# A change to a kernel

A Trainium2 kernel in Tile for eight cores. Each change is traced through the code before it is run; then its result is given, and at the end why.

## The inputs

From the reference program:

~~~python
kernel_name = 'mk_sandwich_d1_jaxref_r8_baf5f8'
~~~

The reference program's inputs, by name, type and shape, before any split over the cores:

~~~text
L0_attn_x: bfloat16 [4, 1024, 128]
L0_attn_w_qkv: bfloat16 [384, 128]
L0_attn_w_out: bfloat16 [128, 128]
L0_attn_sorf_signs: bfloat16 [16, 4, 3, 64]
L0_attn_sorf_scales: bfloat16 [16, 4, 64]
L0_ffn_gate_w: bfloat16 [8, 128]
L0_ffn_gate_b: bfloat16 [8]
L0_ffn_w1: bfloat16 [8, 128, 512]
L0_ffn_b1: bfloat16 [8, 512]
L0_ffn_w2: bfloat16 [8, 512, 128]
L0_ffn_b2: bfloat16 [8, 128]
~~~

## The kernel

This version passes the check below. Parts that the changes do not touch are left out, as marked.

~~~python
import numpy as np
import ml_dtypes
import concourse.bass as bass
import concourse.tile as tile
from concourse import mybir
from concourse.libnrt import (
    PhysicalAddress,
    get_dma_mask_from_physical,
    logical_to_physical_core_id,
)
F32 = mybir.dt.float32
BF16 = mybir.dt.bfloat16
ACT = mybir.ActivationFunctionType
OP = mybir.AluOpType
AX = mybir.AxisListType
POOL = mybir.EngineType.Pool
NT = 512
NJ = 4
NH = 16
HD = 8
NM = 32
NE = 8
def input_shard_spec():
    return {"L0_attn_x": (("core_a", "core_b"), "hbm", None)}
def _hadamard(n):
    h = np.array([[1.0]])
    while h.shape[0] < n:
        h = np.block([[h, h], [h, -h]])
    return h
def _consts():
    packs = []
    for group in (_const_a(), _const_b()):
        cols, parts, off = {}, [], 0
        for name, arr in group:
            full = np.zeros((128, arr.shape[1]), np.float32)
            full[: arr.shape[0]] = arr
            cols[name] = (off, arr.shape[1], arr.shape[0])
            off += arr.shape[1]
            parts.append(full)
        packs.append((cols, np.concatenate(parts, axis=1).astype(ml_dtypes.bfloat16)))
    return packs
def _const_a():
    return [("ident", np.eye(128)), ("center", np.eye(128) - 1.0 / 128)]
def _const_b():
    h64 = _hadamard(64)
    e16 = np.zeros((NH, 128))
    e16[np.arange(128) // HD, np.arange(128)] = 1.0
    hmask = np.zeros((128, NH))
    hmask[np.arange(128), np.arange(128) // HD] = 1.0
    smask = np.zeros((128, 4, 9))
    for p in range(128):
        smask[p, p // NM, :] = 1.0
    return [
        ("e16", e16),
        ("h64", h64),
        ("h8rep", np.tile(h64[:, :HD], (1, NH))),
        ("hmask", hmask),
        ("hmaskS", hmask / 4096.0),
        ("smask", np.tile(smask.reshape(128, 36), (1, 4))),
    ]
def _rope():
    freqs = 10000.0 ** (-np.arange(0, HD, 2, dtype=np.float64) / HD)
    out = np.zeros((2, 128, 2, NT), np.float32)
    j, p = np.meshgrid(np.arange(NJ), np.arange(128), indexing="ij")
    sign = np.where(np.arange(128) % 2 == 0, -1.0, 1.0)[:, None]
    for half in range(2):
        pos = np.maximum(half * NT + 4 * p.ravel() + j.ravel() - 1, 0)
        d = np.arange(128) % HD
        ang = freqs[d // 2][:, None] * pos[None, :]
        out[half, :, 0] = np.cos(ang)
        out[half, :, 1] = sign * np.sin(ang)
    return out.reshape(2, 128, 2 * NT).astype(ml_dtypes.bfloat16)
def _route(arm, rank):
    base = arm.logical - arm.logical % 8
    src = arm.pa.phys
    dst = logical_to_physical_core_id(base + rank, arm.node_id_4, trn_type="TRN2")
    pa = PhysicalAddress.from_phys(dst)
    return pa.pnc, pa.rid, get_dma_mask_from_physical(src, dst)
STAGES = (
# ... lines 80 to 83 left out
def kernel(tc, ins, outs):
# ... lines 85 to 91 left out
    zrow_d = nc.inline_tensor(np.zeros((1, NE * 512), ml_dtypes.bfloat16), name="zrow")
# ... lines 93 to 100 left out
    ):
        def sb(shape, dt, name):
            return sp.tile(shape, dt, name=name)
        def ps(shape, dt=F32, name="b"):
            return pp.tile(shape, dt, name=name, tag="b")
        srx = wp.tile([128, 2, 144], BF16, name="srx")
        gbuf = [wp.tile([128, 8, 256], BF16, name=f"gbuf{h}") for h in range(2)]
        with tc.collective(
            replica_groups=[list(range(8))], shared_outs=[srx[:], gbuf[0][:], gbuf[1][:]], sems=3
        ) as cc:
            wkv = wp.tile([128, 2, 128], BF16, name="wkv")
# ... lines 112 to 114 left out
            cstA = wp.tile([128, packA.shape[1]], BF16, name="cstA")
            nc.sync.dma_start(out=cstA[:], in_=packA_d[:, :])
            x_sb = wp.tile([128, NJ, 128], BF16, name="x_sb")
# ... lines 118 to 121 left out
            cstB = wp.tile([128, packB.shape[1]], BF16, name="cstB")
            nc.scalar.dma_start(out=cstB[:], in_=packB_d[:, :])
            sg = wp.tile([NH, 192], BF16, name="sg")
# ... lines 125 to 128 left out
            gx = wp.tile([128, NM], BF16, name="gx")
# ... lines 130 to 133 left out
            s1b = wp.tile([128, 1], BF16, name="s1b")
# ... lines 135 to 137 left out
            wq = wp.tile([128, 128], BF16, name="wq")
            nc.gpsimd.dma_start(out=wq[:], in_=ins["L0_attn_w_qkv"][0:128, :])
            half = nc.sync.partition_id() % 2
            rope = wp.tile([128, 2, NT], BF16, name="rope")
# ... lines 142 to 145 left out
            wo = wp.tile([128, 128], BF16, name="wo")
            nc.sync.dma_start(out=wo[:], in_=ins["L0_attn_w_out"][:, :])
            gw = wp.tile([NE, 128], BF16, name="gw")
            nc.sync.dma_start(out=gw[:], in_=ins["L0_ffn_gate_w"][:, :])
            gbc = wp.tile([NE, 1], BF16, name="gbc")
            nc.sync.dma_start(out=gbc[:], in_=ins["L0_ffn_gate_b"].rearrange("(e o) -> e o", o=1))
            b2r = wp.tile([NE, 128], BF16, name="b2r")
            nc.sync.dma_start(out=b2r[:], in_=ins["L0_ffn_b2"][:, :])
            wl = wp.tile([128, NE, 512], BF16, name="wl")
            w1 = [wp.tile([128, 2, 512], BF16, name=f"w1_{i}") for i in range(4)]
            w2 = [wp.tile([128, 2, 4, 128], BF16, name=f"w2_{i}") for i in range(4)]
            for i in range(4):
                e2 = slice(2 * i, 2 * i + 2)
                nc.sync.dma_start(
                    out=w1[i][0:127], in_=ins["L0_ffn_w1"][e2, 0:127, :].rearrange("e d h -> d e h")
                )
                nc.sync.dma_start(out=w1[i][127:128], in_=ins["L0_ffn_b1"][e2, :].unsqueeze(0))
                if i == 0:
                    nc.sync.dma_start(
                        out=wl[0:127],
                        in_=ins["L0_ffn_w1"][:, 127:128, :].rearrange("e o h -> o e h").broadcast_to([127, NE, 512]),
                    )
                    nc.sync.dma_start(
                        out=wl[127:128], in_=zrow_d[:, :].rearrange("o (e h) -> o e h", e=NE)
                    )
            for i in range(4):
                nc.sync.dma_start(
                    out=w2[i][:],
                    in_=ins["L0_ffn_w2"][2 * i : 2 * i + 2].rearrange("e (p b) o -> p e b o", b=4),
                )
            def fold(e):
                w = w1[e // 2][:, e % 2, :]
                nc.gpsimd.tensor_tensor(w, w, wl[:, e, :], op=OP.subtract)
            def C(name):
                tile_, cols = (cstA, colsA) if name in colsA else (cstB, colsB)
                o, n, r = cols[name]
                return tile_[0:r, o : o + n]
            ident = C("ident")
            zero = sb([128, NT], BF16, "zero")
            nc.vector.memset(zero[:], 0.0)
            def spin(n):
                pz = ps([128, NT])
                for _ in range(n):
                    nc.tensor.matmul(pz[:], lhsT=zero[:, 0:128], rhs=zero[:], start=True, stop=True)
            spin(6)
            warm = sb([128, 1], F32, "warm")
            nc.vector.memset(warm[:], 0.0)
# ... lines 193 to 197 left out
            def rstd(var, n, name):
                ve = sb([128, n], F32, name + "_ve")
                nc.vector.tensor_scalar(ve[:], var, 1e-5, None, op0=OP.add)
                r = sb([128, n], F32, name)
                nc.gpsimd.tensor_tensor(r[:], ve[:], mhalf[:, 0:n], op=OP.pow)
                return r
# ... lines 204 to 209 left out
            for j in range(NJ):
                nc.tensor.transpose(px[:, j, :], x_sb[:, j, :], ident)
            def swapped(out, w):
                wp_ = w.rearrange("p (i two) -> p i two", two=2)
                op_ = out.rearrange("p (i two) -> p i two", two=2)
                for two in range(2):
                    nc.tensor.matmul(
                        op_[:, :, two], lhsT=C("center"), rhs=wp_[:, :, 1 - two], start=True, stop=True
                    )
# ... lines 219 to 226 left out
            xT = sb([128, NJ, 128], BF16, "xT")
# ... lines 228 to 232 left out
            wch = sb([128, 256], BF16, "wch")
# ... lines 234 to 250 left out
            r2 = sb([128, NJ], F32, "r2")
            nc.gpsimd.tensor_tensor(r2[:], r1[:], r1[:], op=OP.mult)
            dg = sb([128, NJ, 128], BF16, "dg")
            nc.gpsimd.tensor_tensor(
                dg[:],
                ident.unsqueeze(1).broadcast_to([128, NJ, 128]),
                r1[:].unsqueeze(2).broadcast_to([128, NJ, 128]),
                op=OP.mult,
            )
            psg = ps([64, 2, 128])
            for t in range(2):
                nc.tensor.matmul(
                    psg[:, t, :], lhsT=sg[:, 64 * (t + 1) : 64 * (t + 2)], rhs=C("e16"), start=True, stop=True
                )
            a1 = sb([64, 128], BF16, "a1")
            nc.vector.tensor_tensor(a1[:], psg[:, 0, :], C("h8rep"), op=OP.mult)
            s3x = sb([64, 128], F32, "s3x")
            nc.scalar.copy(s3x[:], psg[:, 1, :])
            def rotate(out, src, h):
                c = slice(256 * h, 256 * h + 256)
                nc.vector.tensor_tensor(out[:], src[:], rope[:, :, c], op=OP.mult)
            pk_ = [ps([128, 2, 256]) for _ in range(2)]
            kt = [sb([128, 2, 256], BF16, f"kt{h}") for h in range(2)]
            for h in range(2):
                c = slice(256 * h, 256 * h + 256)
                nc.tensor.matmul(pk_[h][:, 0, :], lhsT=wch[:, 0:128], rhs=xTf[:, c], start=True, stop=True)
                nc.tensor.matmul(pk_[h][:, 1, :], lhsT=wsw[:], rhs=xTf[:, c], start=True, stop=True)
            pb = ps([64, 128])
            nc.tensor.matmul(pb[:], lhsT=C("h64"), rhs=a1[:], start=True, stop=True)
            a2 = sb([64, 128], BF16, "a2")
            rotate(kt[0], pk_[0], 0)
            nc.vector.tensor_tensor(a2[:], pb[:], s3x[:], op=OP.mult)
            wcl = sb([128, 256], BF16, "wcl")
            nc.vector.tensor_tensor(wcl[:], pc[:], wch[:], op=OP.subtract)
            pcm = ps([128, NH, NM])
            nc.tensor.matmul(
                pcm[:], lhsT=a2[:], rhs=C("h64")[:, 0:NM].unsqueeze(1).broadcast_to([64, NH, NM]), start=True, stop=True
            )
            wbd = sb([128, NH, NM], BF16, "wbd")
            nc.vector.tensor_tensor(wbd[:], pcm[:], gm[:], op=OP.mult)
            wbdf = wbd[:].rearrange("p h m -> p (h m)")
            rotate(kt[1], pk_[1], 1)
            pkv = [ps([128, 2, 256]) for _ in range(2)]
            ksq = sb([128, NJ, 128], F32, "ksq")
            for jj in range(2):
                for i in range(2):
                    j = 2 * jj + i
                    nc.tensor.matmul(pkv[jj][:, i, :], lhsT=xT[:, j, :], rhs=wch[:], start=True, stop=False)
                    nc.tensor.matmul(pkv[jj][:, i, :], lhsT=xT[:, j, :], rhs=wcl[:], start=False, stop=True)
                nc.scalar.activation(ksq[:, 2 * jj : 2 * jj + 2, :], pkv[jj][:, :, 0:128], ACT.Square)
            xc = sb([128, NJ, 128], F32, "xc")
            nc.gpsimd.tensor_tensor(
                xc[:], x_sb[:], mv[:, :, 0:1].broadcast_to([128, NJ, 128]), op=OP.subtract
            )
            ptq = ps([128, 128], BF16)
            nc.tensor.transpose(ptq[:], wq[:], ident)
            wqT = sb([128, 128], BF16, "wqT")
            nc.scalar.copy(wqT[:], ptq[:])
            kphi = sb([128, NJ, NT], BF16, "kphi")
            nraw = sb([128, NJ, NH], F32, "nraw")
            enk = sb([128, NJ, NH], F32, "enk")
            wv = sb([128, NJ, NH], F32, "wv")
            vext = sb([128, NJ, NH, 9], F32, "vext")
            vhi = sb([128, NJ, 144], BF16, "vhi")
            vlo = sb([128, NJ, 144], BF16, "vlo")
            vf = vext[:].rearrange("p j h c -> p j (h c)")
            def norm_half(jj):
                sl = slice(2 * jj, 2 * jj + 2)
                nc.vector.tensor_reduce(
                    nraw[:, sl, :],
                    ksq[:, sl, :].rearrange("p j (h d) -> p j h d", d=HD),
                    axis=AX.X,
                    op=OP.add,
                )
                nc.vector.tensor_tensor(
                    nraw[:, sl, :], nraw[:, sl, :], r2[:, sl].unsqueeze(2).broadcast_to([128, 2, NH]), op=OP.mult
                )
                nc.scalar.activation(enk[:, sl, :], nraw[:, sl, :], ACT.Exp, scale=-0.5)
                nc.gpsimd.tensor_copy(vext[:, sl, :, 8], enk[:, sl, :])
            def value_half(jj):
                sl = slice(2 * jj, 2 * jj + 2)
                nc.vector.tensor_tensor(
                    wv[:, sl, :], enk[:, sl, :], r1[:, sl].unsqueeze(2).broadcast_to([128, 2, NH]), op=OP.mult
                )
                nc.vector.tensor_tensor(
                    vext[:, sl, :, 0:8],
                    pkv[jj][:, :, 128:256].rearrange("p j (h d) -> p j h d", d=HD),
                    wv[:, sl, :].unsqueeze(3).broadcast_to([128, 2, NH, HD]),
                    op=OP.mult,
                )
                nc.gpsimd.tensor_copy(vhi[:, sl, :], vf[:, sl, :])
            def value_lo(jj):
                sl = slice(2 * jj, 2 * jj + 2)
                nc.vector.tensor_tensor(vlo[:, sl, :], vf[:, sl, :], vhi[:, sl, :], op=OP.subtract)
            def kfeat(j):
                pk = ps([128, NT])
                c = slice(128 * (j % 2), 128 * (j % 2) + 128)
                for n in range(2):
                    nc.tensor.matmul(
                        pk[:], lhsT=kt[j // 2][:, n, c], rhs=wbdf, start=(n == 0), stop=(n == 1)
                    )
                nc.scalar.activation(kphi[:, j, :], pk[:], ACT.Exp, scale=r1[:, j : j + 1])
            pxn = ps([128, NJ, 128])
            for j in range(NJ):
                nc.tensor.matmul(pxn[:, j, :], lhsT=x_sb[:, j, :], rhs=dg[:, j, :], start=True, stop=True)
            kfeat(0)
            norm_half(0)
            kfeat(1)
            norm_half(1)
            value_half(0)
            xnT = sb([128, NT], BF16, "xnT")
            nc.scalar.copy(xnT[:], pxn[:].rearrange("p j t -> p (j t)"))
            kfeat(2)
            pqw = ps([128, 2, 128])
            nc.tensor.matmul(pqw[:, 0, :], lhsT=C("center"), rhs=wqT[:], start=True, stop=True)
            swapped(pqw[:, 1, :], wqT[:])
            wqh = sb([128, 2, 128], BF16, "wqh")
            nc.scalar.copy(wqh[:], pqw[:])
            kfeat(3)
            value_half(1)
            value_lo(0)
            value_lo(1)
            pq, qt, qsq = [], [], []
            for h in range(2):
                pq.append(ps([128, 2, 256]))
                qt.append(sb([128, 2, 256], BF16, f"qt{h}"))
                qsq.append(sb([128, 256], BF16, f"qsq{h}"))
                for n in range(2):
                    nc.tensor.matmul(
                        pq[h][:, n, :], lhsT=wqh[:, n, :], rhs=xnT[:, 256 * h : 256 * h + 256], start=True, stop=True
                    )
            rotate(qt[0], pq[0], 0)
            pS = ps([128, 4, 36])
            def smat(j):
                for hb in range(4):
                    for n, vv in enumerate((vhi, vlo)):
                        nc.tensor.matmul(
                            pS[:, hb, :],
                            lhsT=kphi[:, j, hb * 128 : (hb + 1) * 128],
                            rhs=vv[:, j, hb * 36 : (hb + 1) * 36],
                            start=(j == 0 and hb == 0 and n == 0),
                            stop=(j == NJ - 1 and hb == 3 and n == 1),
                        )
            for j in range(NJ):
                smat(j)
            sloc = sb([128, 144], F32, "sloc")
            nc.vector.tensor_tensor(sloc[:], pS[:].rearrange("p a b -> p (a b)"), C("smask"), op=OP.mult)
            sme = sb([128, 2, 144], BF16, "sme")
            nc.vector.tensor_copy(sme[:, 0, :], sloc[:])
            nc.vector.tensor_tensor(sme[:, 1, :], sloc[:], sme[:, 0, :], op=OP.subtract)
            rotate(qt[1], pq[1], 1)
            for arm in tc.SwitchCoreId([POOL], n=128):
                pid_, rid_, mask_ = _route(arm, (arm.logical % 8) ^ 1)
                cc.remote_dma(
                    srx[:], sme[:], remote_sem=cc.sems[0], pid=pid_, routing_id=rid_, dma_engine_mask=mask_
                )
                cc.wait_inc(cc.sems[0], bin(mask_).count("1"), acquire=[srx[:]])
            H = range(2)
            qphi = sb([128, 4, NT], BF16, "qphi")
            po = [None, None]
            def qfeat(h):
                c = slice(256 * h, 256 * h + 256)
                for g in range(2):
                    pk = ps([128, 2, 256])
                    for q in range(2):
                        hb = 2 * g + q
                        for n in range(2):
                            nc.tensor.matmul(
                                pk[:, q, :], lhsT=wbdf[:, hb * 128 : (hb + 1) * 128], rhs=qt[h][:, n, :],
                                start=(q == 0 and n == 0), stop=(q == 1 and n == 1),
                            )
                    nc.scalar.activation(qphi[:, 2 * g : 2 * g + 2, c], pk[:], ACT.Exp)
            def omat(h, src, first):
                for hb in range(4):
                    for i in range(2):
                        j = 2 * h + i
                        for n in range(2):
                            nc.tensor.matmul(
                                po[h][:, i, hb * 4 : hb * 4 + 4, :],
                                lhsT=qphi[:, hb, j * 128 : (j + 1) * 128],
                                rhs=src[:, n, hb * 36 : (hb + 1) * 36],
                                start=(first and n == 0 and i == 0 and hb == 0),
                                stop=(not first and n == 1 and i == 1 and hb == 3),
                            )
            pwo = ps([128, 128], BF16)
            nc.tensor.transpose(pwo[:], wo[:], ident)
            gwf = sb([NE, 128], F32, "gwf")
            nc.gpsimd.tensor_tensor(
                gwf[:], gw[:], gw[:, 127:128].broadcast_to([NE, 128]), op=OP.subtract
            )
            nc.gpsimd.tensor_copy(gwf[:, 127:128], gbc[:])
            qfeat(0)
            woT = sb([128, 128], F32, "woT")
            nc.scalar.copy(woT[:], pwo[:])
            pn = ps([128, 2, 2, NH])
            eq = sb([128, NJ, NH], F32, "eq")
            def qnorm(h):
                nc.scalar.activation(qsq[h][:], pq[h][:, 0, :], ACT.Square)
                for i in range(2):
                    nc.tensor.matmul(
                        pn[:, h, i, :], lhsT=qsq[h][:, i * 128 : (i + 1) * 128], rhs=C("hmask"), start=True, stop=True
                    )
                nc.vector.tensor_scalar(
                    eq[:, 2 * h : 2 * h + 2, :], pn[:, h], 174.0, 2.0 * float(np.log(32e-6)), op0=OP.min, op1=OP.add
                )
                nc.scalar.activation(eq[:, 2 * h : 2 * h + 2, :], eq[:, 2 * h : 2 * h + 2, :], ACT.Exp, scale=0.5)
            qnorm(0)
            po[0] = ps([128, 2, NH, 9])
            omat(0, sme, True)
            omat(0, srx, False)
            qfeat(1)
            qnorm(1)
            po[1] = ps([128, 2, NH, 9])
            omat(1, sme, True)
            omat(1, srx, False)
            pgw = ps([128, NE])
            nc.tensor.transpose(pgw[:], gwf[:], identf[0:NE, 0:NE])
            gwT = sb([128, NE], F32, "gwT")
            nc.scalar.copy(gwT[:], pgw[:])
            nhi = sb([128, NT], BF16, "nhi")
            x1 = [sb([128, 2, 128], F32, f"x1_{h}") for h in H]
            x1c = [sb([128, 2, 128], F32, f"x1c_{h}") for h in H]
            gate = [sb([128, 2, NE], F32, f"gate{h}") for h in H]
            acc = [sb([128, 2, 128], F32, f"acc{h}") for h in H]
            nf = [sb([128, 256], F32, f"nf{h}") for h in H]
            n1 = [sb([128, 2, 128], F32, f"n1_{h}") for h in H]
            for h in H:
                nc.gpsimd.memset(n1[h][:, :, 127:128], 1.0)
            for e in range(4):
                fold(e)
            osb = [sb([128, 2, 128], F32, f"osb{h}") for h in H]
            rec = [sb([128, 2, NH], F32, f"rec{h}") for h in H]
            oT = [sb([128, 2, 128], F32, f"oT{h}") for h in H]
            lg = [sb([128, 2, NE], F32, f"lg{h}") for h in H]
            ex = [sb([128, 2, NE], F32, f"ex{h}") for h in H]
            zs = [sb([128, 2], F32, f"zs{h}") for h in H]
            pnt, pat, pot, plg = {}, {}, {}, {}
            m2, ra, m3, r3 = {}, {}, {}, {}
            def stats(src, name):
                s_ = sb([128, 2, 6], F32, name + "_s")
                m_ = sb([128, 2, 2], F32, name + "_m")
                for i in range(2):
                    nc.vector.bn_stats(s_[:, i, :], src[:, i, :])
                for i in range(2):
                    nc.vector.bn_aggr(m_[:, i, :], s_[:, i, :])
                return m_
            def heads_out(h):
                sl = slice(2 * h, 2 * h + 2)
                nc.vector.tensor_tensor(rec[h][:], po[h][:, :, :, 8], eq[:, sl, :], op=OP.max)
                nc.vector.reciprocal(rec[h][:], rec[h][:])
                nc.vector.tensor_tensor(
                    osb[h][:].rearrange("p j (h d) -> p j h d", d=HD),
                    po[h][:, :, :, 0:8],
                    rec[h][:].unsqueeze(3).broadcast_to([128, 2, NH, HD]),
                    op=OP.mult,
                )
                pot[h] = ps([128, 2, 128])
                for i in range(2):
                    nc.tensor.transpose(pot[h][:, i, :], osb[h][:, i, :], identf[:])
                nc.scalar.copy(oT[h][:], pot[h][:])
            def project_out(h):
                pat[h] = ps([128, 2, 128])
                for i in range(2):
                    nc.tensor.matmul(pat[h][:, i, :], lhsT=oT[h][:, i, :], rhs=woT[:], start=True, stop=True)
            mr = [sb([128, 2], F32, f"mr{h}") for h in H]
            cov = [sb([128, 2], F32, f"cov{h}") for h in H]
            uv = [sb([128, 2], F32, f"uv{h}") for h in H]
            ln1s = [sb([128, 2, 6], F32, f"ln1s{h}") for h in H]
            ccj = sb([128, 2, 128], F32, "ccj")
            def ln1_bn(h, i):
                nc.vector.bn_stats(ln1s[h][:, i, :], pat[h][:, i, :])
            def ln1(h):
                m2[h] = sb([128, 2, 2], F32, f"m2_{h}")
                for i in range(2):
                    nc.vector.bn_aggr(m2[h][:, i, :], ln1s[h][:, i, :])
                ve = sb([128, 2], F32, f"ve{h}")
                nc.vector.tensor_scalar(ve[:], m2[h][:, :, 1], 1e-5, None, op0=OP.add)
                ra[h] = sb([128, 2], F32, f"ra{h}")
                nc.gpsimd.tensor_tensor(ra[h][:], ve[:], mhalf[:, 0:2], op=OP.pow)
                nc.vector.reciprocal(uv[h][:], ve[:])
                nc.vector.tensor_tensor_reduce(
                    out=ccj[:, 0, :], in0=pat[h][:, 0, :], in1=xc[:, 2 * h, :], scale=1.0 / 64, scalar=0.0,
                    op0=OP.mult, op1=OP.add, accum_out=cov[h][:, 0:1],
                )
                nc.vector.tensor_tensor(uv[h][:], uv[h][:], m2[h][:, :, 1], op=OP.mult)
                nc.vector.tensor_tensor_reduce(
                    out=ccj[:, 1, :], in0=pat[h][:, 1, :], in1=xc[:, 2 * h + 1, :], scale=1.0 / 64, scalar=0.0,
                    op0=OP.mult, op1=OP.add, accum_out=cov[h][:, 1:2],
                )
                nc.vector.tensor_tensor(uv[h][:], uv[h][:], vxe[:, 2 * h : 2 * h + 2], op=OP.add)
            def ln2(h):
                w = sb([128, 2], F32, f"w{h}")
                for i in range(2):
                    nc.vector.scalar_tensor_tensor(
                        w[:, i : i + 1], cov[h][:, i : i + 1], ra[h][:, i : i + 1], uv[h][:, i : i + 1],
                        op0=OP.mult, op1=OP.add,
                    )
                r3[h] = sb([128, 2], F32, f"r3{h}")
                nc.gpsimd.tensor_tensor(r3[h][:], w[:], mhalf[:, 0:2], op=OP.pow)
                for i in range(2):
                    nc.vector.scalar_tensor_tensor(
                        x1[h][:, i, :], pat[h][:, i, :], ra[h][:, i : i + 1], xc[:, 2 * h + i, :],
                        op0=OP.mult, op1=OP.add,
                    )
                nc.vector.tensor_tensor(mr[h][:], m2[h][:, :, 0], ra[h][:], op=OP.mult)
            def normed(h):
                pnt[h] = ps([128, 256])
                for i in range(2):
                    nc.vector.tensor_scalar(
                        n1[h][:, i, 0:127], x1[h][:, i, 0:127], mr[h][:, i : i + 1], r3[h][:, i : i + 1],
                        op0=OP.subtract, op1=OP.mult,
                    )
                    nc.tensor.transpose(pnt[h][:, i * 128 : (i + 1) * 128], n1[h][:, i, :], identf[:])
            def nhi_copy(h):
                nc.scalar.copy(nhi[:, 256 * h : 256 * h + 256], pnt[h][:])
            def residual(h):
                sl = slice(2 * h, 2 * h + 2)
                dm = sb([128, 2], F32, f"dm{h}")
                nc.gpsimd.tensor_tensor(dm[:], mv[:, sl, 0], mr[h][:], op=OP.subtract)
                nc.gpsimd.tensor_tensor(
                    x1c[h][:], x1[h][:], dm[:].unsqueeze(2).broadcast_to([128, 2, 128]), op=OP.add
                )
            def nf_copy(h):
                nc.vector.tensor_copy(nf[h][:], pnt[h][:])
            def logits(h):
                plg[h] = ps([128, 2, NE])
                for i in range(2):
                    nc.tensor.matmul(
                        plg[h][:, i, :], lhsT=nf[h][:, i * 128 : (i + 1) * 128], rhs=gwT[:], start=True, stop=True
                    )
            def top2(h):
                nc.vector.tensor_copy(lg[h][:], plg[h][:])
                mx = sb([128, 2, 8], F32, f"mx{h}")
                for i in range(2):
                    nc.vector.max(mx[:, i, :], lg[h][:, i, :])
                nc.vector.tensor_tensor(
                    ex[h][:], lg[h][:], mx[:, :, 0:1].broadcast_to([128, 2, NE]), op=OP.subtract
                )
                nc.scalar.activation(ex[h][:], ex[h][:], ACT.Exp)
                nc.vector.tensor_tensor(
                    gate[h][:], lg[h][:], mx[:, :, 1:2].broadcast_to([128, 2, NE]), op=OP.is_ge
                )
            def gates(h):
                nc.vector.tensor_reduce(zs[h][:], ex[h][:], axis=AX.X, op=OP.add)
                nc.vector.tensor_tensor(gate[h][:], gate[h][:], ex[h][:], op=OP.mult)
                nc.vector.reciprocal(zs[h][:], zs[h][:])
                nc.vector.tensor_tensor(
                    gate[h][:], gate[h][:], zs[h][:].unsqueeze(2).broadcast_to([128, 2, NE]), op=OP.mult
                )
            pgt, gT, py0 = {}, {}, {}
            def bias_a(h):
                gb16 = sb([128, 2, NE], BF16, f"gateb{h}")
                nc.gpsimd.tensor_copy(gb16[:], gate[h][:])
                pgt[h] = ps([NE, 2, 128], BF16)
                for i in range(2):
                    nc.tensor.transpose(pgt[h][:, i, :], gb16[:, i, :], ident)
                gT[h] = sb([NE, 2, 128], BF16, f"gT{h}")
                nc.scalar.copy(gT[h][:], pgt[h][:])
            def bias_b(h):
                py0[h] = ps([128, 2, 128])
                for i in range(2):
                    nc.tensor.matmul(py0[h][:, i, :], lhsT=gT[h][:, i, :], rhs=b2r[:], start=True, stop=True)
                nc.vector.tensor_tensor(acc[h][:], acc[h][:], py0[h][:], op=OP.add)
            def l1_mm(e, j0, nj):
                w1v = w1[e // 2][:, e % 2, :].rearrange("d (p b) -> d b p", b=4)
                n = nj * 128
                per = NT // n
                phs = []
                for g in range(4 // per):
                    ph = ps([128, per, n])
                    for q in range(per):
                        nc.tensor.matmul(
                            ph[:, q, :], lhsT=w1v[:, g * per + q, :], rhs=nhi[:, j0 * 128 : j0 * 128 + n],
                            start=True, stop=True,
                        )
                    phs.append(ph)
                return phs
            def l1_ht(e, j0, nj):
                return hp.tile([128, 4, nj * 128], BF16, name="ht", tag=f"ht{nj}", bufs=3)
            def l1_ev(e, nj, phs, ht, g, engine):
                per = NT // (nj * 128)
                dst = ht[:, g * per : (g + 1) * per, :]
                if engine is nc.scalar:
                    nc.scalar.activation(dst, phs[g][:], ACT.Relu)
                else:
                    nc.vector.tensor_scalar(dst, phs[g][:], 0.0, None, op0=OP.max)
            def layer2(e, j0, nj, ht):
                py = ps([128, nj, 128])
                for i in range(nj):
                    for b in range(4):
                        nc.tensor.matmul(
                            py[:, i, :],
                            lhsT=ht[:, b, i * 128 : (i + 1) * 128],
                            rhs=w2[e // 2][:, e % 2, b, :],
                            start=(b == 0),
                            stop=(b == 3),
                        )
                return py
            def combine(e, j0, nj, py, shared):
                h, k = j0 // 2, j0 % 2
                if shared:
                    dst = acc[h] if e == 0 else hp.tile([128, 2, 128], F32, name="tmp", tag="tmp", bufs=3)
                    nc.vector.tensor_tensor(
                        dst[:], py[:], gate[h][:, :, e : e + 1].broadcast_to([128, 2, 128]), op=OP.mult
                    )
                    if e:
                        nc.gpsimd.tensor_tensor(acc[h][:], acc[h][:], dst[:], op=OP.add)
                    return
                for i in range(nj):
                    nc.vector.scalar_tensor_tensor(
                        acc[h][:, k + i, :], py[:, i, :], gate[h][:, k + i, e : e + 1], acc[h][:, k + i, :],
                        op0=OP.mult, op1=OP.add,
                    )
            ov = out_d.rearrange("c l e -> (c l) e").rearrange("(r p j) e -> p r j e", r=8, j=NJ)
            m4, r4 = {}, {}
            xo = [sb([128, 2, 128], BF16, f"xo{h}") for h in H]
            def stats_row(h, i):
                s_ = sb([128, 6], F32, f"ln3s{h}{i}")
                m_ = sb([128, 2], F32, f"ln3m{h}{i}")
                nc.vector.bn_stats(s_[:], acc[h][:, i, :])
                nc.vector.bn_aggr(m_[:], s_[:])
                ve = sb([128, 1], F32, f"ln3v{h}{i}")
                nc.vector.tensor_scalar(ve[:], m_[:, 1:2], 1e-5, None, op0=OP.add)
                r_ = sb([128, 1], F32, f"ln3r{h}{i}")
                nc.gpsimd.tensor_tensor(r_[:], ve[:], mhalf[:, 0:1], op=OP.pow)
                nc.vector.tensor_scalar(acc[h][:, i, :], acc[h][:, i, :], m_[:, 0:1], None, op0=OP.subtract)
                return r_
            def norm_row(h, i, r_):
                nc.vector.scalar_tensor_tensor(
                    xo[h][:, i, :], acc[h][:, i, :], r_[:], x1c[h][:, i, :], op0=OP.mult, op1=OP.add
                )
            def final_stats(h):
                m4[h] = stats(acc[h], f"ln3_{h}")
                r4[h] = rstd(m4[h][:, :, 1], 2, f"r4{h}")
            def final_norm(h):
                engine = nc.gpsimd
                engine.tensor_tensor(
                    acc[h][:], acc[h][:], m4[h][:, :, 0:1].broadcast_to([128, 2, 128]), op=OP.subtract
                )
                engine.tensor_tensor(
                    acc[h][:], acc[h][:], r4[h][:].unsqueeze(2).broadcast_to([128, 2, 128]), op=OP.mult
                )
                engine.tensor_tensor(xo[h][:], acc[h][:], x1c[h][:], op=OP.add)
            def final_send(h):
                for arm in tc.SwitchCoreId([POOL, mybir.EngineType.SP], n=128):
                    me = arm.logical % 8
                    pid_, rid_, mask_ = _route(arm, 0)
                    cc.remote_dma(
                        gbuf[h][:, me, :],
                        xo[h][:].rearrange("p j e -> p (j e)"),
                        remote_sem=cc.sems[1 + h],
                        pid=pid_,
                        routing_id=rid_,
                        dma_engine_mask=mask_,
                    )
                    if me == 0:
                        tot = 0
                        base = arm.logical - me
                        d0 = arm.pa.phys
                        for r in range(8):
                            s = logical_to_physical_core_id(base + r, arm.node_id_4, trn_type="TRN2")
                            tot += bin(get_dma_mask_from_physical(s, d0)).count("1")
                        cc.wait_inc(cc.sems[1 + h], tot, acquire=[gbuf[h][:]])
                        nc.sync.dma_start(
                            out=ov[:, :, 2 * h : 2 * h + 2, :],
                            in_=gbuf[h][:].rearrange("p r (j e) -> p r j e", e=128),
                        )
            N = len(STAGES)
            hts, phs = [None] * N, [None] * N
            def first(s):
                phs[s] = l1_mm(*STAGES[s])
                hts[s] = l1_ht(*STAGES[s])
            def evac(s, engines):
                for g, engine in enumerate(engines):
                    l1_ev(STAGES[s][0], STAGES[s][2], phs[s], hts[s], g, engine)
            A, V = nc.scalar, nc.vector
            heads_out(0)
            project_out(0)
            heads_out(1)
            project_out(1)
            spin(11)
            for i in range(2):
                ln1_bn(0, i)
            ln1(0)
            ln2(0)
            ln1_bn(1, 0)
            normed(0)
            nhi_copy(0)
            ln1_bn(1, 1)
            ln1(1)
            first(0)
            evac(0, (A, A))
            nf_copy(0)
            first(1)
            logits(0)
            ln2(1)
            top2(0)
            evac(1, (A, A))
            residual(0)
            for e in range(4, NE):
                fold(e)
            gates(0)
            normed(1)
            nhi_copy(1)
            for s in range(N):
                py = layer2(*STAGES[s], hts[s])
                if s + 2 < N:
                    first(s + 2)
                combine(*STAGES[s], py, s < 12)
                if s + 2 < N:
                    if s + 2 < 8:
                        evac(s + 2, (A, A))
                    elif STAGES[s + 2][2] == 2:
                        evac(s + 2, (A, V if s % 2 else A))
                    else:
                        evac(s + 2, (A if s % 2 else V,))
                if s == 0:
                    nf_copy(1)
                    logits(1)
                    top2(1)
                    gates(1)
                    residual(1)
                if s == 2:
                    bias_a(0)
                    bias_b(0)
                if s == 7:
                    bias_a(1)
                    final_stats(0)
                    final_norm(0)
                if s == 8:
                    final_send(0)
                if s == 9:
                    bias_b(1)
                if s == N - 3:
                    ra2 = stats_row(1, 0)
                if s == N - 2:
                    norm_row(1, 0, ra2)
            rb2 = stats_row(1, 1)
            norm_row(1, 1, rb2)
            final_send(1)
~~~

## The check

Each version is built for the chip and then run in the instruction-level simulator with its race detector on. The run must end, and the outputs must be finite and agree with the reference within bounds. A version can fail by a data race, a semaphore race, a deadlock, NaN or inf, wrong values, a read of memory that it has not written, or a refusal by the build. The simulator fills memory that was never written with NaN and refuses most reads of bytes that still belong to an earlier tile. Tile gives a tile its slot at its first write; tiles of one tag take their slots in the order in which the code first writes them, while other ready work may be reordered; a deadlock over slots is found when the kernel is built.

## Change 1, to the kernel above

~~~diff
--- before.py
+++ after.py
@@ -162,11 +162,13 @@
                 nc.sync.dma_start(out=w1[i][127:128], in_=ins["L0_ffn_b1"][e2, :].unsqueeze(0))
                 if i == 0:
                     nc.sync.dma_start(
-                        out=wl[0:127],
-                        in_=ins["L0_ffn_w1"][:, 127:128, :].rearrange("e o h -> o e h").broadcast_to([127, NE, 512]),
-                    )
+                        out=wl[127:128], in_=zrow_d[:, :].rearrange("o (e h) -> o e h", e=NE)
+                    )
+                if i % 2 == 0:
+                    e4 = slice(2 * i, 2 * i + 4)
                     nc.sync.dma_start(
-                        out=wl[127:128], in_=zrow_d[:, :].rearrange("o (e h) -> o e h", e=NE)
+                        out=wl[0:127, e4, :],
+                        in_=ins["L0_ffn_w1"][e4, 127:128, :].rearrange("e o h -> o e h").broadcast_to([127, 4, 512]),
                     )
             for i in range(4):
                 nc.sync.dma_start(
@@ -269,23 +271,27 @@
             def rotate(out, src, h):
                 c = slice(256 * h, 256 * h + 256)
                 nc.vector.tensor_tensor(out[:], src[:], rope[:, :, c], op=OP.mult)
+            pb = ps([64, 128])
+            nc.tensor.matmul(pb[:], lhsT=C("h64"), rhs=a1[:], start=True, stop=True)
+            wcl = sb([128, 256], BF16, "wcl")
+            nc.vector.tensor_tensor(wcl[:], pc[:], wch[:], op=OP.subtract)
+            a2 = sb([64, 128], BF16, "a2")
+            nc.vector.tensor_tensor(a2[:], pb[:], s3x[:], op=OP.mult)
             pk_ = [ps([128, 2, 256]) for _ in range(2)]
             kt = [sb([128, 2, 256], BF16, f"kt{h}") for h in range(2)]
             for h in range(2):
                 c = slice(256 * h, 256 * h + 256)
                 nc.tensor.matmul(pk_[h][:, 0, :], lhsT=wch[:, 0:128], rhs=xTf[:, c], start=True, stop=True)
                 nc.tensor.matmul(pk_[h][:, 1, :], lhsT=wsw[:], rhs=xTf[:, c], start=True, stop=True)
-            pb = ps([64, 128])
-            nc.tensor.matmul(pb[:], lhsT=C("h64"), rhs=a1[:], start=True, stop=True)
-            a2 = sb([64, 128], BF16, "a2")
-            rotate(kt[0], pk_[0], 0)
-            nc.vector.tensor_tensor(a2[:], pb[:], s3x[:], op=OP.mult)
-            wcl = sb([128, 256], BF16, "wcl")
-            nc.vector.tensor_tensor(wcl[:], pc[:], wch[:], op=OP.subtract)
             pcm = ps([128, NH, NM])
             nc.tensor.matmul(
                 pcm[:], lhsT=a2[:], rhs=C("h64")[:, 0:NM].unsqueeze(1).broadcast_to([64, NH, NM]), start=True, stop=True
             )
+            ptq = ps([128, 128], BF16)
+            nc.tensor.transpose(ptq[:], wq[:], ident)
+            wqT = sb([128, 128], BF16, "wqT")
+            nc.scalar.copy(wqT[:], ptq[:])
+            rotate(kt[0], pk_[0], 0)
             wbd = sb([128, NH, NM], BF16, "wbd")
             nc.vector.tensor_tensor(wbd[:], pcm[:], gm[:], op=OP.mult)
             wbdf = wbd[:].rearrange("p h m -> p (h m)")
@@ -293,19 +299,17 @@
             pkv = [ps([128, 2, 256]) for _ in range(2)]
             ksq = sb([128, NJ, 128], F32, "ksq")
             for jj in range(2):
-                for i in range(2):
-                    j = 2 * jj + i
-                    nc.tensor.matmul(pkv[jj][:, i, :], lhsT=xT[:, j, :], rhs=wch[:], start=True, stop=False)
-                    nc.tensor.matmul(pkv[jj][:, i, :], lhsT=xT[:, j, :], rhs=wcl[:], start=False, stop=True)
+                for n, ww in enumerate((wch, wcl)):
+                    for i in range(2):
+                        nc.tensor.matmul(
+                            pkv[jj][:, i, :], lhsT=xT[:, 2 * jj + i, :], rhs=ww[:],
+                            start=(n == 0 and i == 0), stop=(n == 1 and i == 1),
+                        )
                 nc.scalar.activation(ksq[:, 2 * jj : 2 * jj + 2, :], pkv[jj][:, :, 0:128], ACT.Square)
             xc = sb([128, NJ, 128], F32, "xc")
             nc.gpsimd.tensor_tensor(
                 xc[:], x_sb[:], mv[:, :, 0:1].broadcast_to([128, NJ, 128]), op=OP.subtract
             )
-            ptq = ps([128, 128], BF16)
-            nc.tensor.transpose(ptq[:], wq[:], ident)
-            wqT = sb([128, 128], BF16, "wqT")
-            nc.scalar.copy(wqT[:], ptq[:])
             kphi = sb([128, NJ, NT], BF16, "kphi")
             nraw = sb([128, NJ, NH], F32, "nraw")
             enk = sb([128, NJ, NH], F32, "enk")
@@ -350,26 +354,29 @@
                         pk[:], lhsT=kt[j // 2][:, n, c], rhs=wbdf, start=(n == 0), stop=(n == 1)
                     )
                 nc.scalar.activation(kphi[:, j, :], pk[:], ACT.Exp, scale=r1[:, j : j + 1])
+            kfeat(0)
+            pqw = ps([128, 2, 128])
+            nc.tensor.matmul(pqw[:, 0, :], lhsT=C("center"), rhs=wqT[:], start=True, stop=True)
+            swapped(pqw[:, 1, :], wqT[:])
+            norm_half(0)
+            kfeat(1)
             pxn = ps([128, NJ, 128])
             for j in range(NJ):
                 nc.tensor.matmul(pxn[:, j, :], lhsT=x_sb[:, j, :], rhs=dg[:, j, :], start=True, stop=True)
-            kfeat(0)
-            norm_half(0)
-            kfeat(1)
             norm_half(1)
             value_half(0)
-            xnT = sb([128, NT], BF16, "xnT")
-            nc.scalar.copy(xnT[:], pxn[:].rearrange("p j t -> p (j t)"))
             kfeat(2)
-            pqw = ps([128, 2, 128])
-            nc.tensor.matmul(pqw[:, 0, :], lhsT=C("center"), rhs=wqT[:], start=True, stop=True)
-            swapped(pqw[:, 1, :], wqT[:])
-            wqh = sb([128, 2, 128], BF16, "wqh")
-            nc.scalar.copy(wqh[:], pqw[:])
-            kfeat(3)
             value_half(1)
             value_lo(0)
             value_lo(1)
+            wqh = sb([128, 2, 128], BF16, "wqh")
+            nc.scalar.copy(wqh[:], pqw[:])
+            xnT = sb([128, NT], BF16, "xnT")
+            nc.scalar.copy(xnT[:], pxn[:].rearrange("p j t -> p (j t)"))
+            kfeat(3)
+            pwo = ps([128, 128], BF16)
+            nc.tensor.transpose(pwo[:], wo[:], ident)
+            woT = sb([128, 128], F32, "woT")
             pq, qt, qsq = [], [], []
             for h in range(2):
                 pq.append(ps([128, 2, 256]))
@@ -393,12 +400,14 @@
                         )
             for j in range(NJ):
                 smat(j)
+            sme = sb([128, 2, 144], BF16, "sme")
             sloc = sb([128, 144], F32, "sloc")
-            nc.vector.tensor_tensor(sloc[:], pS[:].rearrange("p a b -> p (a b)"), C("smask"), op=OP.mult)
-            sme = sb([128, 2, 144], BF16, "sme")
-            nc.vector.tensor_copy(sme[:, 0, :], sloc[:])
+            pSf = pS[:].rearrange("p a b -> p (a b)")
+            nc.vector.tensor_tensor(sme[:, 0, :], pSf, C("smask"), op=OP.mult)
+            nc.vector.tensor_tensor(sloc[:], pSf, C("smask"), op=OP.mult)
             nc.vector.tensor_tensor(sme[:, 1, :], sloc[:], sme[:, 0, :], op=OP.subtract)
-            rotate(qt[1], pq[1], 1)
+            for e in range(2):
+                fold(e)
             for arm in tc.SwitchCoreId([POOL], n=128):
                 pid_, rid_, mask_ = _route(arm, (arm.logical % 8) ^ 1)
                 cc.remote_dma(
@@ -432,20 +441,14 @@
                                 start=(first and n == 0 and i == 0 and hb == 0),
                                 stop=(not first and n == 1 and i == 1 and hb == 3),
                             )
-            pwo = ps([128, 128], BF16)
-            nc.tensor.transpose(pwo[:], wo[:], ident)
             gwf = sb([NE, 128], F32, "gwf")
             nc.gpsimd.tensor_tensor(
                 gwf[:], gw[:], gw[:, 127:128].broadcast_to([NE, 128]), op=OP.subtract
             )
             nc.gpsimd.tensor_copy(gwf[:, 127:128], gbc[:])
-            qfeat(0)
-            woT = sb([128, 128], F32, "woT")
-            nc.scalar.copy(woT[:], pwo[:])
             pn = ps([128, 2, 2, NH])
             eq = sb([128, NJ, NH], F32, "eq")
             def qnorm(h):
-                nc.scalar.activation(qsq[h][:], pq[h][:, 0, :], ACT.Square)
                 for i in range(2):
                     nc.tensor.matmul(
                         pn[:, h, i, :], lhsT=qsq[h][:, i * 128 : (i + 1) * 128], rhs=C("hmask"), start=True, stop=True
@@ -454,15 +457,16 @@
                     eq[:, 2 * h : 2 * h + 2, :], pn[:, h], 174.0, 2.0 * float(np.log(32e-6)), op0=OP.min, op1=OP.add
                 )
                 nc.scalar.activation(eq[:, 2 * h : 2 * h + 2, :], eq[:, 2 * h : 2 * h + 2, :], ACT.Exp, scale=0.5)
+            nc.scalar.copy(woT[:], pwo[:])
+            nc.scalar.activation(qsq[0][:], pq[0][:, 0, :], ACT.Square)
+            qfeat(0)
             qnorm(0)
+            rotate(qt[1], pq[1], 1)
+            nc.scalar.activation(qsq[1][:], pq[1][:, 0, :], ACT.Square)
             po[0] = ps([128, 2, NH, 9])
             omat(0, sme, True)
+            qfeat(1)
             omat(0, srx, False)
-            qfeat(1)
-            qnorm(1)
-            po[1] = ps([128, 2, NH, 9])
-            omat(1, sme, True)
-            omat(1, srx, False)
             pgw = ps([128, NE])
             nc.tensor.transpose(pgw[:], gwf[:], identf[0:NE, 0:NE])
             gwT = sb([128, NE], F32, "gwT")
@@ -476,7 +480,7 @@
             n1 = [sb([128, 2, 128], F32, f"n1_{h}") for h in H]
             for h in H:
                 nc.gpsimd.memset(n1[h][:, :, 127:128], 1.0)
-            for e in range(4):
+            for e in range(2, NE):
                 fold(e)
             osb = [sb([128, 2, 128], F32, f"osb{h}") for h in H]
             rec = [sb([128, 2, NH], F32, f"rec{h}") for h in H]
@@ -504,9 +508,11 @@
                     rec[h][:].unsqueeze(3).broadcast_to([128, 2, NH, HD]),
                     op=OP.mult,
                 )
+            def heads_t(h):
                 pot[h] = ps([128, 2, 128])
                 for i in range(2):
                     nc.tensor.transpose(pot[h][:, i, :], osb[h][:, i, :], identf[:])
+            def heads_c(h):
                 nc.scalar.copy(oT[h][:], pot[h][:])
             def project_out(h):
                 pat[h] = ps([128, 2, 128])
@@ -597,15 +603,15 @@
                 nc.vector.tensor_tensor(
                     gate[h][:], gate[h][:], zs[h][:].unsqueeze(2).broadcast_to([128, 2, NE]), op=OP.mult
                 )
+                nc.vector.tensor_copy(gb16[h][:], gate[h][:])
             pgt, gT, py0 = {}, {}, {}
+            gb16 = [sb([128, 2, NE], BF16, f"gateb{h}") for h in H]
             def bias_a(h):
-                gb16 = sb([128, 2, NE], BF16, f"gateb{h}")
-                nc.gpsimd.tensor_copy(gb16[:], gate[h][:])
                 pgt[h] = ps([NE, 2, 128], BF16)
                 for i in range(2):
-                    nc.tensor.transpose(pgt[h][:, i, :], gb16[:, i, :], ident)
+                    nc.tensor.transpose(pgt[h][:, i, :], gb16[h][:, i, :], ident)
                 gT[h] = sb([NE, 2, 128], BF16, f"gT{h}")
-                nc.scalar.copy(gT[h][:], pgt[h][:])
+                nc.vector.tensor_copy(gT[h][:], pgt[h][:])
             def bias_b(h):
                 py0[h] = ps([128, 2, 128])
                 for i in range(2):
@@ -626,7 +632,7 @@
                     phs.append(ph)
                 return phs
             def l1_ht(e, j0, nj):
-                return hp.tile([128, 4, nj * 128], BF16, name="ht", tag=f"ht{nj}", bufs=3)
+                return hp.tile([128, 4, nj * 128], BF16, name="ht", tag=f"ht{nj}", bufs=4)
             def l1_ev(e, nj, phs, ht, g, engine):
                 per = NT // (nj * 128)
                 dst = ht[:, g * per : (g + 1) * per, :]
@@ -718,69 +724,84 @@
             N = len(STAGES)
             hts, phs = [None] * N, [None] * N
             def first(s):
-                phs[s] = l1_mm(*STAGES[s])
-                hts[s] = l1_ht(*STAGES[s])
+                if phs[s] is None:
+                    phs[s] = l1_mm(*STAGES[s])
+                    hts[s] = l1_ht(*STAGES[s])
             def evac(s, engines):
                 for g, engine in enumerate(engines):
                     l1_ev(STAGES[s][0], STAGES[s][2], phs[s], hts[s], g, engine)
             A, V = nc.scalar, nc.vector
+            def out_matrix(h):
+                po[h] = ps([128, 2, NH, 9])
+                omat(h, sme, True)
+                omat(h, srx, False)
             heads_out(0)
+            spin(3)
+            heads_t(0)
+            heads_c(0)
+            qnorm(1)
+            out_matrix(1)
             project_out(0)
-            heads_out(1)
-            project_out(1)
-            spin(11)
+            spin(10)
             for i in range(2):
                 ln1_bn(0, i)
             ln1(0)
             ln2(0)
-            ln1_bn(1, 0)
             normed(0)
             nhi_copy(0)
-            ln1_bn(1, 1)
-            ln1(1)
+            heads_out(1)
             first(0)
             evac(0, (A, A))
             nf_copy(0)
+            heads_t(1)
+            heads_c(1)
             first(1)
             logits(0)
-            ln2(1)
+            evac(1, (A, A))
             top2(0)
-            evac(1, (A, A))
+            gates(0)
+            project_out(1)
             residual(0)
-            for e in range(4, NE):
-                fold(e)
-            gates(0)
-            normed(1)
-            nhi_copy(1)
             for s in range(N):
                 py = layer2(*STAGES[s], hts[s])
                 if s + 2 < N:
                     first(s + 2)
-                combine(*STAGES[s], py, s < 12)
-                if s + 2 < N:
-                    if s + 2 < 8:
-                        evac(s + 2, (A, A))
-                    elif STAGES[s + 2][2] == 2:
-                        evac(s + 2, (A, V if s % 2 else A))
+                combine(*STAGES[s], py, s < 8)
+                for t in [s + 2] if s + 2 < N else []:
+                    if t >= 12:
+                        evac(t, (A,))
                     else:
-                        evac(s + 2, (A if s % 2 else V,))
+                        evac(t, (A, V if t > 6 and t % 2 else A))
                 if s == 0:
+                    ln1_bn(1, 0)
+                    ln1_bn(1, 1)
+                    ln1(1)
+                if s == 1:
+                    ln2(1)
+                if s == 2:
+                    normed(1)
+                    nhi_copy(1)
+                    residual(1)
+                if s == 3:
                     nf_copy(1)
                     logits(1)
+                if s == 4:
                     top2(1)
+                if s == 5:
                     gates(1)
-                    residual(1)
-                if s == 2:
+                if s == 3:
                     bias_a(0)
+                if s == 6:
                     bias_b(0)
                 if s == 7:
                     bias_a(1)
+                if s == 8:
                     final_stats(0)
                     final_norm(0)
-                if s == 8:
-                    final_send(0)
                 if s == 9:
                     bias_b(1)
+                if s == 10:
+                    final_send(0)
                 if s == N - 3:
                     ra2 = stats_row(1, 0)
                 if s == N - 2:
~~~

### Trace

1. Hunks in order.
- `wl`: the broadcast is split into two DMAs with `e4`; the `zrow_d` row goes first.
- `pb`, `wcl`, `a2` move before `pk_`; `ptq`/`wqT` move up before `rotate(kt[0], ...)`. All PSUM tiles share tag "b".
- `pkv`: one start and one stop per bank instead of two groups.
- `kfeat`, `pqw`, `pxn`, `wqh`, `xnT` and `pwo` are reordered.
- `sme` is written straight from `pSf`; folds 0 and 1 come before the send.
- `qsq` squares, `woT`, `qfeat(1)` and `rotate(qt[1])` are reordered. `po[1]` goes into `out_matrix`, and `qnorm(1)` moves later.
- Folds become `range(2, NE)`; `heads_out` splits off `heads_t` and `heads_c`.
- `gb16` is filled in `gates`; `gT` is copied by VectorE; `ht` gets `bufs=4`.
- Schedule: `first` gets a guard, `combine` gets `s < 8` instead of `s < 12`, evacuation engines change, and half 1's work is spread over s = 0 to 5. `final_stats(0)` goes to s = 8 and `final_send(0)` to s = 10.

2. Does `wl` get all its bytes? At i = 0, `e4` is 0:4; at i = 2 it is 4:8. Rows 0:127 are covered for eight experts, and row 127 by `zrow_d`. Folds 0 and 1 run first and folds 2 to 7 later, so each expert is folded exactly once. The old `range(4, NE)` loop is removed. This closes.

3. Do the early moves read unwritten names? `pb` reads `a1`, written just above. `a2` reads `pb` and `s3x`. `wcl` reads `pc` and `wch`, which come from the left-out part, and the old code read them a few lines later. `ptq` reads `wq`, loaded by the GpSimd DMA. Every writer precedes its reader.

4. Does the `pkv` group still sum correctly? For jj = 0 the order is (wch,i0,start), (wch,i1), (wcl,i0), (wcl,i1,stop). The Trainium skill's PSUM page says that a start clears the bits over the whole 2 KiB bank, and that a matmul without it overwrites where the bit is clear and adds where it is set. The tile is 2*256*4 = 2048 bytes, one bank. So i1 overwrites with `wch`, and both `wcl` products then add. The values are the same as before.

5. Are slots of tag "b" over-held? The pool's `bufs` is left out; PSUM has eight banks. Around `kfeat`, the tiles held are `pkv[0]`, `pkv[1]`, `pqw`, `pxn` and a `pk` or two, so about six. At `pS` they are `pwo`, `pq[0]`, `pq[1]` and `pS`. Around `out_matrix(1)` they are `pn`, `po[0]`, a spin tile, `pot[0]` and `po[1]`. At `first(1)` they are `pot[1]`, two `ph`, and earlier tiles whose readers precede. In the loop they are `pat[1]` (until `ln2(1)` at s = 1), `py`, two or three `ph`, and in some stages `pnt[1]`, `plg[1]`, a `pgt` or a `py0`. No count passes eight with a reader stuck behind the allocation; no cycle shows.

6. Does `sme` hold the right pair? `sme[:, 0, :]` is the masked `pSf` rounded to BF16, `sloc` is the same product in F32, and `sme[:, 1, :]` is their difference. Each instruction has one PSUM input and one SBUF input. Legal and equal.

7. Attention order: `qsq[1]` is squared before `qnorm(1)`, which writes `eq[:, 2:4]`; `heads_out(1)` comes after. `qt[1]` is rotated before `qfeat(1)`, and `out_matrix(1)` follows both. `heads_c(0)` precedes `project_out(0)`, and `heads_c(1)` precedes `project_out(1)`. `srx` is still awaited by `wait_inc` before `omat(0, srx, False)`. This is in order.

8. Which stages belong to which half? `STAGES` is left out, but the passing version fixes what matters. It ran `final_stats(0)` after `combine` at s = 7, and half 0 needs eight experts, one per stage and half. `combine(..., s < 12)` uses shapes `[128, 2, 128]`, so nj = 2 for s below 12. Therefore s = 0..7 are all eight experts of half 0, and s >= 8 is half 1.

9. Do the delayed half-1 steps fit? The first stage of half 1 is 8, and `first(8)` is issued at s = 6. `nhi_copy(1)` is at s = 2 and `gates(1)` at s = 5. `bias_a(1)` at s = 7 reads `gb16[1]`, written at s = 5. `bias_a(0)` at s = 3 reads `gb16[0]`, written before the loop. `final_stats(0)` at s = 8 follows `bias_b(0)` at s = 6. These hold.

10. Who first writes `acc[1]` now? Under `shared`, `dst = acc[h] if e == 0` makes expert 0's product the plain initial write. Half 1's expert 0 had to be a shared stage in the passing code, hence among s = 8..11. The call is now `combine(*STAGES[s], py, s < 8)`, so at s = 8 `shared` is False. `combine` itself is not in the diff.
- s = 0: h = 0, shared, so `acc[0]` gets its initial write when e = 0.
- s = 7: h = 0, shared, an add into `acc[0]`.
- s = 8: h = 1, not shared. It runs `nc.vector.scalar_tensor_tensor(acc[h][:, k + i, :], py[:, i, :], gate[...], acc[h][:, k + i, :], op0=OP.mult, op1=OP.add)`. The last input is `acc[1]`.

11. Is `acc[1]` written elsewhere earlier? It is made by `acc = [sb([128, 2, 128], F32, f"acc{h}") for h in H]` with no memset. The other uses outside `combine` are `bias_b(1)` at s = 9, which reads and adds, and `stats_row(1, ...)` and `norm_row(1, ...)`, which come later. All follow s = 8 and all read it. So s = 8 reads 2*128 F32 per partition that nothing wrote, on every schedule and every core. Left to run on, the NaN fill would pass through the add to `xo[1]` and the output.

12. Remaining places: `evac(t, (A,))` for t >= 12 fits one-group stages, nj = 1, as the former `else` branch did if those stages are nj = 1; the constant is left out. `gT` copied by VectorE reads BF16 PSUM into SBUF, which is allowed. `bufs=4` on `ht2` adds 4*256*2 = 2048 bytes, and on `ht1` 1024; growth is small.

13. Weighing: everything up to s = 7 appears sound. The certain fault is the unshared combine at s = 8 using `acc[1]` as an addend before any write. The forecast is a failure as a read of never-written memory, with NaN in the output as the other face of the same fault.

Verdict before the run: it reads memory that it has not written, or goes out of bounds (chance of passing: 5 in 100).

### Result

The version read memory that it had not written, or went out of bounds.

~~~text
concourse.bass_interp.WorkerFailure: Worker process crashed during simulation: 1 (exit code 1), 2 (exit code 1), 3 (exit code 1), 4 (exit code 1), 5 (exit code 1), 6 (exit code 1), 7 (exit code 1), 8 (exit code 1)
Worker 1 raised RuntimeError: Attempt to read data for sbuf tensor acc1_717 (id: 85) accessed memory that's uninitialized
(The other workers' errors are in this exception's `raised`, and on stderr.)
~~~

## Trying a fix

Step 10, with step 11, already finds this: worker 1's `acc1_717` (id 85) is `acc[1]`, taken as an addend once `s < 8` sends half 1's expert 0 down the unshared path. The repair must supply a plain first write, best inside `combine`, keeping that limit.

~~~diff
--- before.py
+++ after.py
@@ -655,5 +655,5 @@
             def combine(e, j0, nj, py, shared):
                 h, k = j0 // 2, j0 % 2
-                if shared:
+                if shared or e == 0:
                     dst = acc[h] if e == 0 else hp.tile([128, 2, 128], F32, name="tmp", tag="tmp", bufs=3)
                     nc.vector.tensor_tensor(
~~~

Expert 0's product becomes the plain write of the whole of `acc[h]`, exactly as in the passing version, where that stage was shared with nj = 2. Later experts and `bias_b(1)` then add to written data. The patch adds no tile and no PSUM bank. The failing version was already built and simulated as far as this read. What remains is the unrun tail: `evac(t, (A,))` likely meets nj = 1 only, and the later `final_send(0)`. Chance of passing: 88 in 100.

The patched version read memory that it had not written, or went out of bounds.

~~~text
concourse.bass_interp.WorkerFailure: Worker process crashed during simulation: 1 (exit code 1), 2 (exit code 1), 3 (exit code 1), 4 (exit code 1), 5 (exit code 1), 6 (exit code 1), 7 (exit code 1), 8 (exit code 1)
Worker 1 raised RuntimeError: Attempt to read data for sbuf tensor ht_1190 (id: 154) accessed memory that's potentially conflicting with
- ht_1083 (line 635, id: 143)
(The other workers' errors are in this exception's `raised`, and on stderr.)
~~~

### A second try, on top of the first

The first fault is gone: `acc1_717` is no longer named, and another that it hid shows. Worker 1 reads `ht_1190` (id 154) where bytes still belong to `ht_1083` (line 635, id 143), an earlier tile of `l1_ht`. For nj = 2, `per` is 2 and `l1_mm` makes two groups, while `zip`-like pairing over `engines` in `evac` writes only as many groups as engines. The changed `evac(t, (A,))` for `t >= 12` writes `ht[:, 0:2, :]`; `layer2` reads all four blocks. The former code chose by `STAGES[s + 2][2] == 2`, so likely a left-out stage from 12 on has nj = 2. The repair must supply one engine per group; `len(phs[t])` gives that for either shape and keeps ScalarE there.

~~~diff
--- before.py
+++ after.py
@@ -770,5 +770,5 @@
                 for t in [s + 2] if s + 2 < N else []:
                     if t >= 12:
-                        evac(t, (A,))
+                        evac(t, (A,) * len(phs[t]))
                     else:
                         evac(t, (A, V if t > 6 and t % 2 else A))
~~~

Each stage from 12 on now has every group of `phs[t]` written into its `ht` tile before `layer2` reads it; with nj = 1 the tuple still has one engine. The second `ph` gains a reader, as in the earlier two-group stages, so its PSUM slot is held a little longer, but the issue order is theirs and shows no cycle. `final_send(0)` and the tail of half 1 remain unseen, a small risk. Chance of passing: 89 in 100.

The patched version passed the check.

The patched version passed and was not run on a chip. The runs show that the first patch alone was not enough; the second alone was not run, though nothing in it writes `acc[1]`. Neither message tests the other hunks alone. The patch cures both faults and orders nothing extra; it gives up unshared combining for expert 0. "`zip`-like pairing" is wrong: `evac` loops over `enumerate(engines)`. The first forecast guessed at left-out `STAGES`, and its "nj = 1 only" is refuted. No further place shows.

## Why change 1 failed

The first rule, that the first accumulation into a tile that nothing has written must store and not add, comes from the code; the refusal comes from the message. In the passing kernel `s < 12` put expert 0 on the storing path. The repair also relies on that stage having two row blocks.

The second rule also comes from the code: each group that `l1_mm` makes needs an evacuation before `layer2` reads the four blocks. The former test of the stage's shape protected this, where the change tested the stage's number.

A chip would be harmed by the code's own logic: whatever SBUF held would be added to half 1's sum, and `layer2` would multiply blocks of `ht` that this stage never wrote. Not run there.

The trace in hindsight. The forecast was right about the first failure. Steps 10 and 11 decided it, and the first run after the patch to `combine` no longer named that tile.

Step 12 left the second fault open. It let `evac(t, (A,))` stand "if those stages are nj = 1", and the first try's result together with the last run shows that at least one stage from 12 on has two groups: were there none, `(A,) * len(phs[t])` would have changed nothing. The former `else` branch did not serve such a stage: it was reached only when nj was not 2.

Step 5's "No count passes eight" cannot be held against the pool, as the pool's `bufs` is left out; the run got past the build, so no slot deadlock was found.

Step 6 is false in "Each instruction has one PSUM input and one SBUF input": that holds for the two products, but the subtraction into `sme[:, 1, :]` reads `sloc` and `sme[:, 0, :]`, both in SBUF. It is legal all the same.

Steps 8 and 10 rest on the left-out `STAGES`. The passing code's shapes show two row blocks for shared stages, but one expert per stage in half order is an inference. That the patched version passes agrees with it and does not prove it.

To carry over. When a change narrows the condition that selects between a storing and an accumulating path, find for each accumulator which call makes its first write and check that this call still stores, since the tile has no memset. When a change replaces a test of a stage's shape by a test of its number, check that every group the shape makes is still written.
